# Decoder layer: causal self-attention stages, cross-attention and a quantised convolutional feed-forward

A Trainium2 kernel in raw Bass, and a series of changes to it. Each change is traced through the code, then its result is given.

A loop over four batches runs three attentions in turn, `wide` and `near` (causal, 3 units per head) and `cross` (8 units per head), each over 16 heads in groups of four. Per head the tensor engine makes row scores in banks of `ps`, the vector engine takes their maxima, and `turn_max` and `negate` turn them into negated rows that the sync engine copies beside the queries by DMA. The tensor engine then scores unit by unit into `ps_s`, the scalar engine exponentiates, one of two engines splits each result into high and low parts, and `weigh` sums them into one of two `ps_o` banks, which `store` divides by the denominator. Every hand-over is a counting semaphore: a `Signal` holds a count per batch and an `ahead` credit, and `n` numbers the groups over all batches. `weigh` trails `score` by `lag` units on the tensor queue.

## The inputs

The reference program's inputs, by name, type and shape:

~~~text
x: float32 [4, 512, 256]
ctx_512: float32 [4, 1024, 128]
L0_attn_Wq: float32 [256, 1024]
L0_attn_Wk: float32 [256, 1024]
L0_attn_Wv: float32 [256, 1024]
L0_attn_Wo: float32 [1024, 256]
L0_attn_bo: float32 [256]
L0_xattn_Wk: float32 [256, 256]
L0_xattn_bk: float32 [256]
L0_xattn_Wq: float32 [256, 256]
L0_xattn_bq: float32 [256]
L0_xattn_Wv: float32 [256, 256]
L0_xattn_bv: float32 [256]
L0_xattn_Wck: float32 [128, 256]
L0_xattn_bck: float32 [256]
L0_xattn_Wcq: float32 [256, 256]
L0_xattn_bcq: float32 [256]
L0_xattn_Wcv: float32 [128, 256]
L0_xattn_bcv: float32 [256]
L0_xattn_Wp: float32 [256, 256]
L0_xattn_bp: float32 [256]
L0_ffn_w1: float32 [1024, 256]
L0_ffn_conv_w: float32 [1024, 1, 3]
L0_ffn_conv_b: float32 [1024]
L0_ffn_w2: float32 [256, 1024]
~~~

## The kernel

This version passes the check below. Parts that the changes do not touch are left out, as marked.

~~~python
from contextlib import ExitStack
import concourse.bass as bass
from concourse import mybir
ALU = mybir.AluOpType
ACT = mybir.ActivationFunctionType
AX = mybir.AxisListType
F32 = mybir.dt.float32
F32R = mybir.dt.float32r
BF16 = mybir.dt.bfloat16
F16 = mybir.dt.float16
P = 128
B, S, D = 4, 512, 256
CTX, CD = 1024, 128
H = 16
TT = S // P
KT = D // P
BANK = 512
HID = 1024
HC = HID // P
KL, QH, QL, KH = range(4)
GRP = 4
ROUND = 12582912.0
EPS = 1e-5
NEG = -1.0e30
MAX_ROW = 96
class Signal:
    def __init__(self, sem, per_batch, ahead=0):
        self.sem, self.per_batch, self.ahead = sem, per_batch, ahead
    def wait(self, eng, b, n):
        eng.wait_ge(self.sem, b * self.per_batch + (self.ahead + n))
class Attention:
    def __init__(self, name, dh, keys, causal, lag, ring, by_vector, sem):
        self.name, self.dh, self.keys, self.causal = name, dh, keys, causal
        self.lag, self.ring = lag, ring
        self.scale = dh ** -0.5
        self.wide = dh == 64
        self.kt = keys // P
        self.rows = 2 * dh if self.wide else MAX_ROW
        self.vcols = 3 * dh + 1
        self.ocols = dh + 1 if self.wide else 3 * dh + 1
        if causal:
            self.units = [[(0, 0)], [(1, 0), (3, 384)], [(2, 0)]]
            self.widths = [512, 512, 256]
            self.row_units = [[(3, 0, 0), (2, 1, 0), (0, 1, 384)], [(1, 2, 0)]]
            self.row_at = {0: 0, 1: 1}
            self.max_at = 0
            self.out_at = 2
        else:
            self.units = [[(j, 0)] for j in range(self.kt)]
            self.widths = [512] * self.kt
            self.row_units = [[(i, 2 * (i % 2), 0)] for i in range(TT)]
            self.row_at = {0: 0, 2: 1, 4: 2, 6: 3}
            self.max_at = 1
            self.out_at = 4
        self.U, self.R = len(self.units), len(self.row_units)
        self.by_vector = by_vector
        self.nv = len(by_vector)
        self.np = self.U - self.nv
        self.loads = 4 if self.wide else 2
        U, R = self.U, self.R
        self.loaded = [Signal(sem(f"{name}_loaded{s}"), 4 * 16 * self.loads) for s in range(GRP)]
        self.max_rows = [Signal(sem(f"{name}_max_rows{s}"), 4 * 32) for s in range(GRP)]
        self.row_ready = Signal(sem(f"{name}_row_ready"), H * R)
        self.row_read = Signal(sem(f"{name}_row_read"), H * R, 2)
        self.maxed = Signal(sem(f"{name}_maxed"), H)
        self.max_turned = Signal(sem(f"{name}_max_turned"), H)
        self.negated = Signal(sem(f"{name}_negated"), H)
        self.scored = Signal(sem(f"{name}_scored"), H * U)
        self.exped = Signal(sem(f"{name}_exped"), H * U, 2)
        self.split_v = Signal(sem(f"{name}_split_v"), H * self.nv)
        self.split_p = Signal(sem(f"{name}_split_p"), H * self.np)
        self.summed = Signal(sem(f"{name}_summed"), H * U, ring)
        self.stored = Signal(sem(f"{name}_stored"), H, 2)
    def blocks(self, u):
        out = []
        for j, c in self.units[u]:
            for qt in range(j if self.causal else 0, TT):
                out.append((j, qt, c + (qt - (j if self.causal else 0)) * P))
        return out
def owners(units, who):
    count, out = {}, []
    for n in range(units):
        w = who(n)
        count[w] = count.get(w, 0) + 1
        out.append((w, count[w]))
    return out
def decoder_layer(nc, a, out):
    ctx = ExitStack()
    with ctx:
        def sb(name, shape, dt, scope=ctx):
            return scope.enter_context(nc.sbuf_tensor(name, shape, dt))
        def sem(name):
            return ctx.enter_context(nc.semaphore(name))
        def sig(name, per_batch, ahead=0):
            return Signal(sem(name), per_batch, ahead)
        ident = sb("ident", [P, P], F32)
        identb = sb("identb", [P, P], BF16)
        ones = sb("ones", [P, P], F32)
# ... lines 99 to 110 left out
        xt = sb("xt", [P, KT, S], F32)
        cs = sb("cs", [P, CTX // P, CD], F32)
        ct = sb("ct", [P, CTX], F32)
        x1 = sb("x1", [P, TT, D], F32)
        x2 = sb("x2", [P, TT, D], F32)
# ... lines 116 to 118 left out
        rstd = sb("rstd", [P, TT], F32)
        mx = sb("mx", [P, GRP, TT], F32)
        nm = sb("nm", [TT, GRP, 2, P], F32R)
        rec = sb("rec", [P, 2, TT], F32)
# ... lines 123 to 175 left out
        v16 = sb("v16", [P, H, TT, 49], BF16, vroom)
        vc16 = sb("vc16", [P, H, CTX // P, 49], BF16, vroom)
        vroom.close()
        v_held = sb("v_held", [P, H * TT * 193], BF16)
# ... lines 180 to 186 left out
        sroom = ExitStack()
        qkd = sb("qkd", [P, GRP, S + CTX], F32R, sroom)
        sroom.close()
        s_held = sb("s_held", [P, 8 * 1024], F32)
        del s_held
        vs64 = sb("vs64", [P, GRP, TT, 193], BF16)
        vs64_room = vs64
        yroom = ExitStack()
        r1 = sb("r1", [P, 2, BANK], F32, yroom)
        yroom.close()
        yroom = ExitStack()
        vs16 = sb("vs16", [P, GRP, CTX // P, 49], BF16, yroom)
        yroom.close()
        y1 = sb("y1", [P, TT, H * 64], F32)
        ps = ctx.enter_context(nc.psum_tensor("ps", [P, 4, BANK], F32))
        ps_s = ctx.enter_context(nc.psum_tensor("ps_s", [P, 2, BANK], F32))
        ps_o = ctx.enter_context(nc.psum_tensor("ps_o", [P, 2, BANK], F32))
        near_stack = nc.dram_tensor("near_stack", (H, 48, 2 * S), F32).ap()
        cross_stack = nc.dram_tensor("cross_stack", (H, 48, S + CTX), F32).ap()
        wide = Attention("wide", 64, S, True, 2, 4, (0,), sem)
        near = Attention("near", 16, S, True, 2, 4, (0,), sem)
        cross = Attention("cross", 16, CTX, False, 4, 8, (3, 6), sem)
        wide.v_src, near.v_src, cross.v_src = v64, v16, vc16
        i_loads, i_consts, i_sums, i_total = sem("i_loads"), sem("i_consts"), sem("i_sums"), sem("i_total")
        i_wq, i_turned, i_kept = sem("i_wq"), sem("i_turned"), sem("i_kept")
        x_in, c_in, w_in, wx_in = sig("x_in", 16), sig("c_in", 16), sig("w_in", 48), sig("wx_in", 7 * 16)
        y_out = sig("y_out", 16, 16)
        N1 = 26
        own1 = owners(N1, lambda n: "act" if n < 2 else "dve")
        p1, p1_act, p1_dve = sig("p1", N1), sig("p1_act", 2), sig("p1_dve", 24)
        v_a, v_b, v_c = sig("v_a", 8), sig("v_b", 8), sig("v_c", 8, 2)
        qk_hi = sig("qk_hi", 16)
        x_bo = sig("x_bo", 1, 1)
        N2 = 30
        own2 = owners(N2, lambda n: "act" if n in (0, 2, 4, 6, 10, 11, 20, 21) else "dve")
        p2, p2_act, p2_dve = sig("p2", N2), sig("p2_act", 8), sig("p2_dve", 22)
        st_hi, st_lo = sig("st_hi", 10), sig("st_lo", 10)
# ... lines 224 to 234 left out
        block = ctx.enter_context(nc.Block())
        everyone = (wide, near, cross)
        def q_rows(k, s, rows, lo, hi):
            return qk1[rows, s, 0, lo:hi] if k.wide else qkd[rows, s, lo:hi]
        def k_rows(k, s, rows, lo, hi):
            return qk1[rows, s, 1, lo:hi] if k.wide else qkd[rows, s, S + lo:S + hi]
        def vslots(k):
            return vs64 if k.wide else vs16
        def probs(k):
            return (p_cross, pl_cross) if k is cross else (p_self, pl_self)
        def ysum(k):
            return y1 if k.wide else (y2 if k is near else y3)
        def upper(t):
            return t.bitcast(BF16).rearrange("p (n two) -> p n two", two=2)[:, :, 1]
        def groups(eng, b, body):
            with eng.Fori(0, H // GRP - 1) as g:
                body(g, eng.snap(b * (H // GRP) + g), False)
            body(H // GRP - 1, eng.snap(b * (H // GRP) + (H // GRP - 1)), True)
        def v_dst(m, part):
            t = vc16 if m < 4 else v16
            at = 2 * (m if m < 4 else m - 4)
            return t[:, :, at:at + 2, 16 * part:16 * part + 16].rearrange("p h t d -> p t h d")
        def v_view(m):
            return vrest[:, m % 2, :].rearrange("p (t h d) -> p t h d", t=2, d=16)
        @block.sync
        def _(eng):
# ... lines 261 to 269 left out
            assert len(setup) == SETUP_LOADS
            for dst, src in setup:
                eng.dma_start(dst, src, allow_slow_non_contiguous=True).then_inc(i_loads, 16)
            def load_head(k, s, g):
                done = k.loaded[s].sem
                if k.wide:
                    half, c = slice(64 * (s // 2), 64 * (s // 2) + 64), bass.ds(2 * g + s % 2, 1)
                    at = bass.ds(g * GRP + (2 * (s % 2) + s // 2), 1)
                    for to, frm in ((qk1[0:64, s], qk[half, c, QH::2, :]), (qk1[64:128, s], qk[half, c, QL:, :]),
                                    (qk2[0:64, s], qk[half, c, KL:QL, :])):
                        eng.dma_start(to.bitcast(F32).unsqueeze(1), frm.bitcast(F32)).then_inc(done, 16)
                else:
                    at = bass.ds(g * GRP + s, 1)
                    stack = near_stack if k is near else cross_stack
                    eng.dma_start(qkd[0:48, s, 0:S + k.keys].bitcast(F32),
                                  stack[at].rearrange("a r n -> (a r) n")).then_inc(done, 16)
                eng.dma_start(vslots(k)[:, s, 0:k.kt, :].unsqueeze(1), k.v_src[:, at, :, :]).then_inc(done, 16)
            def max_row(k, s):
                for part in range(2):
                    r = slice(MAX_ROW + part, MAX_ROW + part + 1)
                    to = qk2[r, s, 1, :] if k.wide else qkd[r, s, 0:S]
                    eng.dma_start(to.bitcast(F32).rearrange("o (a n) -> o a n", a=TT),
                                  nm[:, s, part, :].bitcast(F32)).then_inc(k.max_rows[s].sem, 16)
            def attend(k, b):
                for s in range(GRP):
                    load_head(k, s, 0)
                first = [eng.snap(b * k.negated.per_batch + (i + 1)) for i in range(2)]
                for i in range(2):
                    eng.wait_ge(k.negated.sem, first[i])
                    max_row(k, i)
                def body(g, n, last):
                    neg = [eng.snap(n * GRP + (i + 3)) for i in range(GRP)]
                    done = [eng.snap(n * (GRP * k.U) + (k.ring + (i + 1) * k.U)) for i in range(GRP)]
                    for i in range(GRP):
                        if not last or i < GRP - 2:
                            eng.wait_ge(k.negated.sem, neg[i])
                            max_row(k, (i + 2) % GRP)
                        if not last:
                            eng.wait_ge(k.summed.sem, done[i])
                            eng.nop()
                            load_head(k, i, g + 1)
                groups(eng, b, body)
            with eng.Fori(0, B) as b:
                eng.wait_ge(cross.summed.sem, eng.snap(b * cross.summed.per_batch + cross.ring))
                for t, name in ((wv, "L0_attn_Wv"), (wq, "L0_attn_Wq"), (wk, "L0_attn_Wk")):
                    eng.dma_start(t[:], a[name].rearrange("(k p) n -> p k n", p=P)).then_inc(w_in.sem, 16)
                eng.dma_start(xs[:].unsqueeze(1), a["x"][bass.ds(b, 1)].rearrange("a (t p) d -> p a t d", p=P))\
                   .then_inc(x_in.sem, 16)
                eng.dma_start(cs[:].unsqueeze(1), a["ctx_512"][bass.ds(b, 1)].rearrange("a (t p) d -> p a t d", p=P))\
                   .then_inc(c_in.sem, 16)
                vcs = eng.snap(b * v_c.per_batch + (v_c.ahead + 8))
                lo = eng.snap(b * p1_dve.per_batch + 24)
                p1s = eng.snap(b * p1.per_batch + N1)
                eng.wait_ge(p1.sem, p1s)
                eng.nop()
# ... lines 325 to 328 left out
                attend(wide, b)
                sm = eng.snap(b * wide.summed.per_batch + (wide.ring + H * wide.U))
                eng.wait_ge(wide.summed.sem, sm)
                for n, name in (("wxck", "L0_xattn_Wck"), ("wxcv", "L0_xattn_Wcv")):
                    eng.dma_start(wx[n][:], a[name]).then_inc(wx_in.sem, 16)
                for n, name in (("wxq", "L0_xattn_Wq"), ("wxk", "L0_xattn_Wk"), ("wxv", "L0_xattn_Wv"),
                                ("wxcq", "L0_xattn_Wcq"), ("wxp", "L0_xattn_Wp")):
                    eng.dma_start(wx[n][:], a[name].rearrange("(k p) n -> p k n", p=P)).then_inc(wx_in.sem, 16)
                los = [eng.snap(b * st_lo.per_batch + (n + 1)) for n in range(10)]
                for n, (which, c, half) in enumerate(STAGED):
                    s = n % 4
                    eng.wait_ge(st_lo.sem, los[n])
                    stack = near_stack if which in ("q", "k") else cross_stack
                    first = half * S + (S if which in ("k", "ck") else 0)
                    lo_at = 2 if which in ("q", "cq") else 1
                    for r in range(3):
                        eng.dma_start(stack[8 * c:8 * c + 8, 16 * r:16 * r + 16, first:first + S],
                                      stage[:, s, int(r == lo_at), :].bitcast(F32)).then_inc(st_out[s].sem, 16)
                outs = [eng.snap(b * st_out[s].per_batch + st_out[s].ahead + st_out[s].per_batch) for s in range(4)]
                ucs = eng.snap(b * u_c.per_batch + (u_c.ahead + 6))
                for s in range(4):
                    eng.wait_ge(st_out[s].sem, outs[s])
# ... lines 351 to 353 left out
                attend(near, b)
                sm = eng.snap(b * near.summed.per_batch + (near.ring + H * near.U))
                eng.wait_ge(near.summed.sem, sm)
                eng.nop()
                attend(cross, b)
            eng.wait_ge(y_out.sem, y_out.ahead + B * 16)
        @block.tensor
        def _(eng):
# ... lines 362 to 364 left out
            for n in range(8):
# ... lines 366 to 372 left out
                for j in range(4):
                    if n < 4:
                        src = w1q[:, 4 * (n % 2) + j, P * (n // 2):P * (n // 2) + P]
                    else:
                        src = w2q[:, j % 2, P * (2 * (n - 4) + j // 2):P * (2 * (n - 4) + j // 2) + P]
                    mm = eng.transpose(bank[:, j * P:(j + 1) * P], src, identb[:, :])
                mm.then_inc(i_turned, 1)
            eng.wait_ge(i_kept, 8)
            def free(b, own, n, act, dve):
                if n >= 4:
                    who, count = own[n - 4]
                    (act if who == "act" else dve).wait(eng, b, count)
            def turn(bank, src, n=4):
                for j in range(n):
                    mm = eng.transpose(bank[:, j * P:(j + 1) * P], src(j), ident[:, :])
                return mm
            def attend(k, b):
                vs = vslots(k)
                pr, pl = probs(k)
                U, R = k.U, k.R
                def row_unit(n, i, r):
                    if r == 0:
                        eng.wait_ge(k.loaded[i % GRP].sem, (n + (i // GRP + 1)) * (16 * k.loads))
                    eng.wait_ge(k.row_read.sem, n * (GRP * R) + (i * R + r - 1 + k.row_read.ahead))
                    if not k.causal and r == 1 and i:
                        eng.wait_ge(k.negated.sem, n * GRP + i)
                    s = i % GRP
                    for qt, bank, c in k.row_units[r]:
                        spans = [(0, P * (qt + 1))] if k.causal else [(0, BANK), (BANK, BANK)]
                        for x, (k0, w) in enumerate(spans):
                            mm = eng.matmul(ps[:, bank + x, c:c + w], q_rows(k, s, slice(0, k.rows), qt * P, (qt + 1) * P),
                                            k_rows(k, s, slice(0, k.rows), k0, k0 + w), start=True, stop=True)
                        if k.causal:
                            mm = eng.matmul(ps[:, bank, c + qt * P:c + (qt + 1) * P], identb[:, :], mask_q[:, :],
                                            start=False, stop=True, skip_group_check=True)
                    mm.then_inc(k.row_ready.sem, 1)
                def turn_max(n, i):
                    eng.wait_ge(k.maxed.sem, n * GRP + (i + 1))
                    eng.transpose(ps[0:TT, 3, 0:P], mx[:, i % GRP, :], ident[:, :]).then_inc(k.max_turned.sem, 1)
                def score(n, i, u):
                    if u == 0:
                        eng.wait_ge(k.max_rows[i].sem, (n + 1) * 32)
                    eng.wait_ge(k.exped.sem, n * (GRP * U) + (i * U + u - 1 + k.exped.ahead))
                    bank = (i * U + u) % 2
                    rows = slice(0, MAX_ROW + 2)
                    for j, c in k.units[u]:
                        q0 = j * P if k.causal else 0
                        w = S - q0
                        dst = ps_s[:, bank, c:c + w]
                        if k.wide:
                            eng.matmul(dst, qk1[:, i, 1, j * P:(j + 1) * P], qk1[:, i, 0, q0:S],
                                       start=True, stop=False)
                            mm = eng.matmul(dst, qk2[rows, i, 0, j * P:(j + 1) * P], qk2[rows, i, 1, q0:S],
                                            start=False, stop=True)
                        else:
                            mm = eng.matmul(dst, k_rows(k, i, rows, j * P, (j + 1) * P), q_rows(k, i, rows, q0, S),
                                            start=True, stop=True)
                        if k.causal:
                            mm = eng.matmul(ps_s[:, bank, c:c + P], identb[:, :], mask_k[:, :],
                                            start=False, stop=True, skip_group_check=True)
                    mm.then_inc(k.scored.sem, 1)
                def weigh(n, i, u):
                    s = (i * U + u) % k.ring
                    if u in k.by_vector:
                        eng.wait_ge(k.split_v.sem, n * (GRP * k.nv) + (i * k.nv + k.by_vector.index(u) + 1))
                    else:
                        at = [x for x in range(U) if x not in k.by_vector].index(u)
                        eng.wait_ge(k.split_p.sem, n * (GRP * k.np) + (i * k.np + at + 1))
                    if u == 0:
                        eng.wait_ge(k.stored.sem, n * GRP + (i - 1 + k.stored.ahead))
                    hi = upper(pr[:, s, :])
                    blocks = k.blocks(u)
                    for x, (j, qt, c) in enumerate(blocks):
                        dst = ps_o[:, i % 2, qt * k.ocols:(qt + 1) * k.ocols]
                        first = u == 0 and x == 0
                        last = u == U - 1
                        hi_t, lo_t = hi[:, c:c + P], pl[:, s, c:c + P]
                        if k.wide:
                            eng.matmul(dst, hi_t, vs[:, i, j, 0:65], start=first, stop=False, skip_group_check=True)
                            eng.matmul(dst[:, 0:64], hi_t, vs[:, i, j, 65:129], start=False, stop=False,
                                       skip_group_check=True)
                            eng.matmul(dst[:, 0:64], hi_t, vs[:, i, j, 129:193], start=False, stop=False,
                                       skip_group_check=True)
                            eng.matmul(dst, lo_t, vs[:, i, j, 0:65], start=False, stop=False, skip_group_check=True)
                            mm = eng.matmul(dst[:, 0:64], lo_t, vs[:, i, j, 65:129], start=False, stop=last,
                                            skip_group_check=True)
                        else:
                            eng.matmul(dst, hi_t, vs[:, i, j, :], start=first, stop=False, skip_group_check=True)
                            mm = eng.matmul(dst, lo_t, vs[:, i, j, :], start=False, stop=last, skip_group_check=True)
                    mm.then_inc(k.summed.sem, 1)
                n0 = eng.snap(b * (H // GRP))
                for i in range(2):
                    for r in range(R):
                        row_unit(n0, i, r)
                        if i == 1 and r == 0:
                            turn_max(n0, 0)
                def body(g, n, last):
                    for t in range(GRP * U + k.lag):
                        i, u = divmod(t, U)
                        if t < GRP * U:
                            score(n, i, u)
                            if u == k.max_at and (not last or i < GRP - 1):
                                turn_max(n, i + 1)
                            if u in k.row_at and (not last or i < 2):
                                row_unit(n, i + 2, k.row_at[u])
                        if t >= k.lag:
                            weigh(n, (t - k.lag) // U, (t - k.lag) % U)
                groups(eng, b, body)
                k.row_read.wait(eng, b, H * R)
                k.negated.wait(eng, b, H)
            with eng.Fori(0, B) as b:
                for n in range(N1):
                    free(b, own1, n, p1_act, p1_dve)
                    bank = ps[:, n % 4, :]
                    if n < 2:
                        if n == 0:
                            x_in.wait(eng, b, 16)
                        mm = turn(bank, lambda t, n=n: xs[:, t, n * P:(n + 1) * P])
                    elif n < 10:
                        if n == 2:
                            p1_act.wait(eng, b, 2)
                            w_in.wait(eng, b, 48)
                        t, half = divmod(n - 2, 2)
# ... lines 496 to 507 left out
                for n in range(N2):
                    free(b, own2, n, p2_act, p2_dve)
                    bank = ps[:, n % 4, :]
                    if n < 8:
                        if n == 0:
                            wide.stored.wait(eng, b, H)
                        mm = turn(bank, lambda t, n=n: y1[:, t, n * P:(n + 1) * P])
                    elif n < 10:
# ... lines 516 to 539 left out
                    elif n < 22:
                        if n == 20:
                            x1_done.wait(eng, b, 1)
                        mm = turn(bank, lambda t, n=n: x1[:, t, (n - 20) * P:(n - 19) * P])
                    elif n < 26 or n >= 28:
                        if n == 22:
                            p2_act.wait(eng, b, 8)
# ... lines 547 to 562 left out
                attend(near, b)
                near.stored.wait(eng, b, H)
                attend(cross, b)
                for n in range(N3):
                    free(b, own3, n, p3_act, p3_dve)
# ... lines 568 to 611 left out
        def _(eng):
            for k in everyone:
                eng.sem_inc(k.exped.sem, k.exped.ahead)
            eng.sem_inc(y_out.sem, y_out.ahead)
            for n in range(8):
                eng.wait_ge(i_turned, n + 1)
                src = ps[:, n % 4, :].bitcast(BF16)[:, 0:512]
                if n < 4:
                    dst = w1t[:, n // 2, 512 * (n % 2):512 * (n % 2) + 512]
                else:
                    dst = w2t[:, 2 * (n - 4):2 * (n - 4) + 2, :].rearrange("p c n -> p (c n)")
                eng.activation(dst, src, ACT.Copy).then_inc(i_kept, 1)
            def attend(k, b):
                pr, _ = probs(k)
                def body(g, n, last):
                    for i in range(GRP):
                        for u in range(k.U):
                            t = i * k.U + u
                            w = k.widths[u]
                            eng.wait_ge(k.scored.sem, n * (GRP * k.U) + (t + 1))
                            eng.wait_ge(k.summed.sem, n * (GRP * k.U) + (t + 1))
                            eng.activation(pr[:, t % k.ring, 0:w], ps_s[:, t % 2, 0:w], ACT.Exp, scale=k.scale)\
                               .then_inc(k.exped.sem, 1)
                groups(eng, b, body)
            def norm_sd(b, n):
                ln_var.wait(eng, b, n)
                eng.activation(sd[:, :], mv[:, :, 1], ACT.Sqrt, bias=eps[:, 0:1]).then_inc(ln_sd.sem, 1)
            with eng.Fori(0, B) as b:
# ... lines 640 to 642 left out
                def v_mid(v):
                    p1_dve.wait(eng, b, v + 1)
                    t, half = divmod(v, 2)
                    eng.activation(v64[:, 8 * half:8 * half + 8, t, 65:129],
                                   r1[:, v % 2, :].rearrange("p (h d) -> p h d", d=64), ACT.Copy).then_inc(v_b.sem, 1)
# ... lines 648 to 668 left out
                def stage_hi(m, n):
                    which, c, half = STAGED[m]
                    p2.wait(eng, b, n + 1)
                    st_out[m % 4].wait(eng, b, 48 * (m // 4))
                    eng.activation(stage[:, m % 4, 0, :], ps[:, n % 4, :], ACT.Identity,
                                   bias=cols[:, COLS[which], c:c + 1]).then_inc(st_hi.sem, 1)
                def v_parts(m):
                    if m < 6:
                        u_f.wait(eng, b, m + 1)
                        eng.activation(v_dst(m, 0), v_view(m), ACT.Copy).then_inc(u_a.sem, 1)
                    if m:
                        u_r.wait(eng, b, m)
                        eng.activation(v_dst(m - 1, 1), v_view(m - 1), ACT.Copy).then_inc(u_b.sem, 1)
# ... lines 682 to 695 left out
                attend(near, b)
                attend(cross, b)
                for n in (0, 1):
                    p3.wait(eng, b, n + 1)
# ... lines 700 to 707 left out
                def silu(c):
                    conved.wait(eng, b, c + 1)
                    eng.activation(ht[:, c, :], conv[:, c % 2, :], ACT.Silu).then_inc(silued.sem, 1)
                    silued.wait(eng, b, c + 1)
                    maxed.wait(eng, b, c - 1)
                    eng.activation(habs[:, c % 2, :], ht[:, c, :], ACT.Abs).then_inc(absed.sem, 1)
# ... lines 714 to 727 left out
        def _(eng):
            for k in everyone:
                eng.sem_inc(k.row_read.sem, k.row_read.ahead)
                eng.sem_inc(k.stored.sem, k.stored.ahead)
            eng.sem_inc(maxed.sem, maxed.ahead)
            eng.memset(eps[:, :], EPS)
            eng.drain()
# ... lines 735 to 749 left out
            def attend(k, b):
                pr, pl = probs(k)
                U, R = k.U, k.R
                y = ysum(k)
                def row_max(n, i, r):
                    eng.wait_ge(k.row_ready.sem, n * (GRP * R) + (i * R + r + 1))
                    for qt, bank, c in k.row_units[r]:
                        w = P * (qt + 1) if k.causal else CTX
                        src = ps[:, bank:bank + 2, :].rearrange("p a n -> p (a n)") if not k.causal else ps[:, bank, :]
                        op = eng.tensor_reduce(mx[:, i % GRP, qt:qt + 1], src[:, c:c + w], AX.X, ALU.max)
                    op.then_inc(k.row_read.sem, 1)
                    if r == R - 1:
                        eng.drain().then_inc(k.maxed.sem, 1)
                def negate(n, i):
                    eng.wait_ge(k.max_turned.sem, n * GRP + (i + 1))
                    src = ps[0:TT, 3, 0:P]
                    s = i % GRP
                    eng.tensor_scalar(nm[:, s, 0, :], src, -1.0, None, ALU.mult)
                    eng.drain()
                    eng.scalar_tensor_tensor(out=nm[:, s, 1, :], in0=src, scalar=-1.0,
                                             in1=nm[:, s, 0, :].bitcast(F32), op0=ALU.mult, op1=ALU.subtract)\
                       .then_inc(k.negated.sem, 1)
                def split(n, i, u):
                    t = i * U + u
                    w = k.widths[u]
                    eng.wait_ge(k.exped.sem, n * (GRP * U) + (t + 1 + k.exped.ahead))
                    s = t % k.ring
                    eng.tensor_tensor(pl[:, s, 0:w], pr[:, s, 0:w], upper(pr[:, s, 0:w]), ALU.subtract)\
                       .then_inc(k.split_v.sem, 1)
                def store(g, n, i):
                    eng.wait_ge(k.summed.sem, n * (GRP * U) + ((i + 1) * U + k.ring))
                    o = ps_o[:, i % 2, 0:TT * k.ocols].rearrange("p (t c) -> p t c", c=k.ocols)
                    eng.reciprocal(rec[:, i % 2, :], o[:, :, k.ocols - 1])
                    if not k.wide:
                        eng.tensor_reduce(osum[:, i % 2, :, :], o[:, :, 0:48].rearrange("p t (a d) -> p t d a", a=3),
                                          AX.X, ALU.add)
                    eng.drain()
                    src = o[:, :, 0:64] if k.wide else osum[:, i % 2, :, :]
                    h = g * GRP + (2 * (i % 2) + i // 2 if k.wide else i)
                    eng.tensor_tensor(y[:, :, bass.ds(h * k.dh, k.dh)], src,
                                      rec[:, i % 2, :].unsqueeze(2).broadcast_to([P, TT, k.dh]), ALU.mult)\
                       .then_inc(k.stored.sem, 1)
                n0 = eng.snap(b * (H // GRP))
                for i in range(2):
                    for r in range(R):
                        row_max(n0, i, r)
                        if i == 1 and r == 0:
                            negate(n0, 0)
                def body(g, n, last):
                    for i in range(GRP):
                        for u in range(U):
                            if u == k.max_at and (not last or i < GRP - 1):
                                negate(n, i + 1)
                            if u in k.row_at and (not last or i < 2):
                                row_max(n, i + 2, k.row_at[u])
                            if u in k.by_vector:
                                split(n, i, u)
                            if u == k.out_at and i:
                                store(g, n, i - 1)
                    store(g, n, GRP - 1)
                groups(eng, b, body)
            def norm(b, x, nth):
                for t in range(TT):
                    eng.bn_stats(stats[:, t, :], x[:, t, :])
                eng.drain()
                for t in range(TT):
                    op = eng.bn_aggr(mv[:, t, :], stats[:, t, :])
                op.then_inc(ln_var.sem, 1)
                ln_sd.wait(eng, b, nth)
                eng.reciprocal(rstd[:, :], sd[:, :])
                eng.drain()
                for t in range(TT):
                    op = eng.tensor_scalar(x[:, t, :], x[:, t, :], mv[:, t, 0:1], rstd[:, t:t + 1],
                                           ALU.subtract, ALU.mult)
                return op
            def scales(src, n, out_scale):
                eng.tensor_scalar(mc[:, :], src, 1e-5, None, ALU.max)
                eng.drain()
                eng.reciprocal(inv[:, :], mc[:, :])
                eng.tensor_scalar(out_scale[:, :], mc[:, :], wscale[:, n:n + 1], 1.0 / 127.0, ALU.mult, ALU.mult)
                eng.drain()
                eng.tensor_scalar(inv[:, :], inv[:, :], 127.0, None, ALU.mult)
                eng.drain()
            with eng.Fori(0, B) as b:
# ... lines 834 to 853 left out
                eng.memset(qkd[0:96].bitcast(F32), 0.0)
                eng.memset(qkd[96:128, :, S:S + CTX].bitcast(F32), 1.0)
                x_bo.wait(eng, b, 1)
                for n in (8, 9):
# ... lines 858 to 863 left out
                def stage_lo(m, n):
                    which, c, half = STAGED[m]
                    st_hi.wait(eng, b, m + 1)
                    eng.scalar_tensor_tensor(out=stage[:, m % 4, 1, :], in0=ps[:, n % 4, :],
                                             scalar=cols[:, COLS[which], c:c + 1],
                                             in1=stage[:, m % 4, 0, :].bitcast(F32), op0=ALU.add,
                                             op1=ALU.subtract).then_inc(p2_dve.sem, 1)
                    eng.drain().then_inc(st_lo.sem, 1)
                def v_rest(m, n):
                    p2.wait(eng, b, n + 1)
                    u_c.wait(eng, b, m - 1)
                    eng.tensor_tensor(vrest[:, m % 2, :].rearrange("p (t d) -> p t d", t=2),
                                      ps[:, n % 4, :].rearrange("p (t d) -> p t d", t=2),
                                      rows[:, 3 if m < 4 else 2, :].unsqueeze(1).broadcast_to([P, 2, D]), ALU.add)\
                       .then_inc(p2_dve.sem, 1)
                    eng.drain().then_inc(u_f.sem, 1)
                    u_a.wait(eng, b, m + 1)
                    eng.tensor_tensor(v_view(m), v_view(m), v_dst(m, 0), ALU.subtract).then_inc(u_r.sem, 1)
# ... lines 882 to 891 left out
                attend(near, b)
                attend(cross, b)
                eng.drain()
                eng.tensor_tensor(y2[:], y2[:], y3[:], ALU.add).then_inc(y_sum.sem, 1)
# ... lines 896 to 916 left out
                for t in range(TT):
                    op = eng.tensor_scalar(diag[:, t, :], ident[:, :], d1[:, t:t + 1], None, ALU.mult)
                op.then_inc(diag_done.sem, 1)
                def convolve(c):
                    mid.wait(eng, b, c + 1)
                    for tap, at in ((0, 0), (2, 2)):
                        op = eng.scalar_tensor_tensor(out=conv[:, c % 2, :], in0=hpad[:, c % 3, at:at + S],
                                                      scalar=convw[:, c, tap:tap + 1], in1=conv[:, c % 2, :],
                                                      op0=ALU.mult, op1=ALU.add)
                        if tap == 0:
                            eng.drain()
                    op.then_inc(conved.sem, 1)
                def largest(c):
                    absed.wait(eng, b, c + 1)
                    if c == 0:
                        eng.tensor_copy(hmax[:, :], habs[:, 0, :])
                    else:
                        eng.tensor_tensor(hmax[:, :], hmax[:, :], habs[:, c % 2, :], ALU.max)
                    eng.drain().then_inc(maxed.sem, 1)
# ... lines 936 to 952 left out
                for t in range(TT):
                    op = eng.tensor_scalar(diag[:, t, :], ident[:, :], inv[:, t:t + 1], None, ALU.mult)
                op.then_inc(diag_done.sem, 1)
                p3_act.wait(eng, b, 6)
# ... lines 957 to 976 left out
        def _(eng):
# ... lines 978 to 993 left out
            def attend(k, b):
                pr, pl = probs(k)
                def body(g, n, last):
                    for i in range(GRP):
                        for u in range(k.U):
                            if u in k.by_vector:
                                continue
                            t = i * k.U + u
                            w = k.widths[u]
                            s = t % k.ring
                            eng.wait_ge(k.exped.sem, n * (GRP * k.U) + (t + 1 + k.exped.ahead))
                            eng.tensor_tensor(pl[:, s, 0:w], pr[:, s, 0:w], upper(pr[:, s, 0:w]), ALU.subtract)\
                               .then_inc(k.split_p.sem, 1)
                groups(eng, b, body)
# ... lines 1008 to 1033 left out
SETUP_LOADS = 13
CONSTS = 1
STAGED = [("ck", 0, 0), ("ck", 0, 1), ("ck", 1, 0), ("ck", 1, 1), ("q", 0, 0), ("k", 0, 0), ("q", 1, 0),
          ("k", 1, 0), ("cq", 0, 0), ("cq", 1, 0)]
COLS = {"q": 0, "k": 1, "cq": 2, "ck": 3}
_INS = ['x', 'ctx_512', 'L0_attn_Wq', 'L0_attn_Wk', 'L0_attn_Wv', 'L0_attn_Wo', 'L0_attn_bo', 'L0_xattn_Wk',
# ... lines 1040 to 1042 left out
def kernel(**inputs):
# ... lines 1044 to 1048 left out
    for name in _INS:
        x = np.ascontiguousarray(inputs[name])
        arrays[f"in_{name}"] = x
        aps[name] = nc.dram_tensor(f"in_{name}", x.shape, mybir.dt.from_np(x.dtype), kind="ExternalInput").ap()
    out = nc.dram_tensor("out_y", (B, S, D), F32, kind="ExternalOutput").ap()
# ... lines 1054 to 1057 left out
~~~

## The check

Each version is built for the chip and then run in the instruction-level simulator with its race detector on. The run must end, and the outputs must be finite and agree with the reference within bounds. A version can fail by a data race (a PSUM bank conflict among them), a semaphore race, a deadlock, NaN or inf, wrong values, a read of memory that it has not written, or a refusal by the build. The simulator fills memory that was never written with NaN and refuses most reads of bytes that still belong to an earlier tile.

## Change 1, to the kernel above

~~~diff
--- before.py
+++ after.py
@@ -205,7 +205,7 @@
         cross_stack = nc.dram_tensor("cross_stack", (H, 48, S + CTX), F32).ap()
         wide = Attention("wide", 64, S, True, 2, 4, (0,), sem)
         near = Attention("near", 16, S, True, 2, 4, (0,), sem)
-        cross = Attention("cross", 16, CTX, False, 4, 8, (3, 6), sem)
+        cross = Attention("cross", 16, CTX, False, 4, 8, (1, 4, 7), sem)
         wide.v_src, near.v_src, cross.v_src = v64, v16, vc16
         i_loads, i_consts, i_sums, i_total = sem("i_loads"), sem("i_consts"), sem("i_sums"), sem("i_total")
         i_wq, i_turned, i_kept = sem("i_wq"), sem("i_turned"), sem("i_kept")
@@ -293,17 +293,15 @@
             def attend(k, b):
                 for s in range(GRP):
                     load_head(k, s, 0)
-                first = [eng.snap(b * k.negated.per_batch + (i + 1)) for i in range(2)]
-                for i in range(2):
-                    eng.wait_ge(k.negated.sem, first[i])
-                    max_row(k, i)
+                k.negated.wait(eng, b, 1)
+                max_row(k, 0)
                 def body(g, n, last):
-                    neg = [eng.snap(n * GRP + (i + 3)) for i in range(GRP)]
+                    neg = [eng.snap(n * GRP + (i + 2)) for i in range(GRP)]
                     done = [eng.snap(n * (GRP * k.U) + (k.ring + (i + 1) * k.U)) for i in range(GRP)]
                     for i in range(GRP):
-                        if not last or i < GRP - 2:
+                        if not last or i < GRP - 1:
                             eng.wait_ge(k.negated.sem, neg[i])
-                            max_row(k, (i + 2) % GRP)
+                            max_row(k, (i + 1) % GRP)
                         if not last:
                             eng.wait_ge(k.summed.sem, done[i])
                             eng.nop()
~~~

The diff sets `cross.by_vector` to `(1, 4, 7)` and makes the sync engine's `attend` issue `max_row` one head ahead of the current one instead of two, with the `negated` waits shifted to match. Two things are to be checked: whether every `score` wait on `max_rows` can be met without a circular wait, and whether `split_v` and `split_p` are counted alike by `weigh` and both splitting engines.

In `cross`, `score(n, i, 0)` awaits `(n + 1) * 32` on `max_rows[i]`, two DMAs of 16 per `max_row`. Step i of the sync `body` awaits `n * GRP + (i + 2)` on `negated`, then calls `max_row(k, (i + 1) % GRP)`. That count comes from `negate(n, i + 1)`, fed by `turn_max` at tensor step t = 8i + 1. The sync wait before it, for head i - 1's sums, needs `weigh` at t = 8i + 3. Both precede t = 8i + 8, where `score(n, i + 1, 0)` stands. For the causal attentions the three steps are 3i, 3i + 1 and 3i + 3. No wait closes a circle, and each slot gets four `max_row` calls per batch.

`(1, 4, 7)` makes `nv` 3 and `np` 5. The vector engine's `split` adds one to `split_v` at units 1, 4 and 7; the `split_p` loop skips those and adds one at 0, 2, 3, 5 and 6. `weigh` awaits `i * k.nv + k.by_vector.index(u) + 1` or `i * k.np + at + 1`, the unit's rank in the same ascending order. Each split needs a score issued four steps before its `weigh`.

Verdict: it passes the check.

Result: the version passed the check.

## Change 2, to the kernel above

~~~diff
--- before.py
+++ after.py
@@ -50,7 +50,8 @@
             self.widths = [512] * self.kt
             self.row_units = [[(i, 2 * (i % 2), 0)] for i in range(TT)]
             self.row_at = {0: 0, 2: 1, 4: 2, 6: 3}
-            self.max_at = 1
+            self.max_at = 5
+            self.neg_at = 5
             self.out_at = 4
         self.U, self.R = len(self.units), len(self.row_units)
         self.by_vector = by_vector
~~~

The diff moves `max_at` of the non-causal attention from unit 1 to unit 5 and adds an attribute `neg_at`. Two things are to be checked: whether bank 3 of `ps` is free of unread row scores when `turn_max` writes it, and whether the `negated` count that `row_unit` awaits at `r == 1` can be reached before the tensor engine issues the `turn_max` behind it.

`row_units` puts units 1 and 3 of a `cross` head in banks 2 and 3. At unit 2 of head i the tensor engine writes head i + 2's unit 1 there, and `turn_max(n, i + 1)` now follows at unit 5. That call awaits only `maxed` for head i + 1, and the `row_read` wait of the row unit at unit 4 covers head i + 2's unit 0 but not its unit 1. Nothing there proves bank 3 read, so this is a fault, but it stands behind an earlier stop.

In the first group's head 0, the tensor engine reaches `row_unit(n, 2, 1)` at unit 2 and awaits `negated` at `n * GRP + i`, which is 2. Only the opening `negate(n0, 0)` has counted, so it is 1. The second comes from `negate(n, 1)`, which the vector engine runs at unit 5. That engine stops at unit 2 in `row_max(n, 2, 1)`, awaiting `row_ready` at 10: eight from the opening and one from `row_unit(n, 2, 0)` make 9. The tenth belongs to the blocked row unit, and `turn_max(n, 1)` is behind it too. `neg_at` is read nowhere in these paths, and the two engines wait on each other.

Verdict: it deadlocks.

Result: the version deadlocked.

~~~text
DeadlockException: Deadlock detected!
simulate(): machine quiescent with 11 timeline(s) still parked — deadlock:
  Core 0: PE waits for DVE, DVE waits for PE.
  The program has branches, so an instruction said to be still to come may never run.
  Core 0: PE is stuck at I-2482 (Matmult, kernel.py:404): cross_negated (Sem150) is 1 and must be >= 2. DVE I-5608 (TensorScalarPtr, kernel.py:770) adds 1 on each pass of its loop, and DVE is stuck in that loop at I-5638; 7 more instructions would add to it.
  Core 0: DVE is stuck at I-5638 (TensorReduce, kernel.py:760): cross_row_ready (Sem146) is 9 and must be >= 10. PE I-2400 (Matmult, kernel.py:404) adds 1 on each pass of its loop, and PE is stuck in that loop at I-2482; 31 more instructions would add to it.
[cut]
~~~

## Change 3, on top of change 1

~~~diff
--- before.py
+++ after.py
@@ -44,13 +44,15 @@
             self.row_units = [[(3, 0, 0), (2, 1, 0), (0, 1, 384)], [(1, 2, 0)]]
             self.row_at = {0: 0, 1: 1}
             self.max_at = 0
+            self.neg_at = 0
             self.out_at = 2
         else:
             self.units = [[(j, 0)] for j in range(self.kt)]
             self.widths = [512] * self.kt
             self.row_units = [[(i, 2 * (i % 2), 0)] for i in range(TT)]
             self.row_at = {0: 0, 2: 1, 4: 2, 6: 3}
-            self.max_at = 1
+            self.max_at = 5
+            self.neg_at = 5
             self.out_at = 4
         self.U, self.R = len(self.units), len(self.row_units)
         self.by_vector = by_vector
@@ -392,8 +394,6 @@
                     if r == 0:
                         eng.wait_ge(k.loaded[i % GRP].sem, (n + (i // GRP + 1)) * (16 * k.loads))
                     eng.wait_ge(k.row_read.sem, n * (GRP * R) + (i * R + r - 1 + k.row_read.ahead))
-                    if not k.causal and r == 1 and i:
-                        eng.wait_ge(k.negated.sem, n * GRP + i)
                     s = i % GRP
                     for qt, bank, c in k.row_units[r]:
                         spans = [(0, P * (qt + 1))] if k.causal else [(0, BANK), (BANK, BANK)]
@@ -406,7 +406,12 @@
                     mm.then_inc(k.row_ready.sem, 1)
                 def turn_max(n, i):
                     eng.wait_ge(k.maxed.sem, n * GRP + (i + 1))
-                    eng.transpose(ps[0:TT, 3, 0:P], mx[:, i % GRP, :], ident[:, :]).then_inc(k.max_turned.sem, 1)
+                    if k.causal:
+                        dst = ps[0:TT, 3, 0:P]
+                    else:
+                        eng.wait_ge(k.stored.sem, n * GRP + (i - 1 + k.stored.ahead))
+                        dst = ps_o[0:TT, i % 2, 384:384 + P]
+                    eng.transpose(dst, mx[:, i % GRP, :], ident[:, :]).then_inc(k.max_turned.sem, 1)
                 def score(n, i, u):
                     if u == 0:
                         eng.wait_ge(k.max_rows[i].sem, (n + 1) * 32)
@@ -462,19 +467,20 @@
                 for i in range(2):
                     for r in range(R):
                         row_unit(n0, i, r)
-                        if i == 1 and r == 0:
-                            turn_max(n0, 0)
+                turn_max(n0, 0)
                 def body(g, n, last):
                     for t in range(GRP * U + k.lag):
                         i, u = divmod(t, U)
                         if t < GRP * U:
                             score(n, i, u)
-                            if u == k.max_at and (not last or i < GRP - 1):
+                            if u == k.max_at and k.causal and (not last or i < GRP - 1):
                                 turn_max(n, i + 1)
                             if u in k.row_at and (not last or i < 2):
                                 row_unit(n, i + 2, k.row_at[u])
                         if t >= k.lag:
                             weigh(n, (t - k.lag) // U, (t - k.lag) % U)
+                        if t < GRP * U and u == k.max_at and not k.causal and (not last or i < GRP - 1):
+                            turn_max(n, i + 1)
                 groups(eng, b, body)
                 k.row_read.wait(eng, b, H * R)
                 k.negated.wait(eng, b, H)
@@ -760,7 +766,7 @@
                         eng.drain().then_inc(k.maxed.sem, 1)
                 def negate(n, i):
                     eng.wait_ge(k.max_turned.sem, n * GRP + (i + 1))
-                    src = ps[0:TT, 3, 0:P]
+                    src = ps[0:TT, 3, 0:P] if k.causal else ps_o[0:TT, i % 2, 384:384 + P]
                     s = i % GRP
                     eng.tensor_scalar(nm[:, s, 0, :], src, -1.0, None, ALU.mult)
                     eng.drain()
@@ -791,12 +797,11 @@
                 for i in range(2):
                     for r in range(R):
                         row_max(n0, i, r)
-                        if i == 1 and r == 0:
-                            negate(n0, 0)
+                negate(n0, 0)
                 def body(g, n, last):
                     for i in range(GRP):
                         for u in range(U):
-                            if u == k.max_at and (not last or i < GRP - 1):
+                            if u == k.neg_at and k.causal and (not last or i < GRP - 1):
                                 negate(n, i + 1)
                             if u in k.row_at and (not last or i < 2):
                                 row_max(n, i + 2, k.row_at[u])
@@ -804,6 +809,8 @@
                                 split(n, i, u)
                             if u == k.out_at and i:
                                 store(g, n, i - 1)
+                            if u == k.neg_at and not k.causal and (not last or i < GRP - 1):
+                                negate(n, i + 1)
                     store(g, n, GRP - 1)
                 groups(eng, b, body)
             def norm(b, x, nth):
~~~

For the non-causal attention, the diff puts the transposed maxima in spare `ps_o` columns, moves `turn_max` and `negate` to unit 5, and drops `row_unit`'s `negated` wait; every opening `turn_max` follows both heads' row units. Two things are to be checked: whether the `stored` wait keeps the transpose clear of live sums in its `ps_o` bank, and whether `negate` finishes reading before `weigh` reuses that bank.

At unit 5 of head i, `turn_max(n, i + 1)` writes columns 384 to 511 of `ps_o` bank (i + 1) % 2. Its wait is `n * GRP + i + 2` on `stored`, which starts at 2, so heads through i - 1 are stored. Head i - 1 was that bank's last user; head i sums in the other bank, and head i + 1 starts at t = 8i + 12. The Trainium skill's page "PSUM — Partial Sum Buffer" has a group's first matmul clear written bits over the whole bank in the quadrants it writes, and no open group is there to lose them. For i > 0 `store(g, n, i - 1)` stands at vector unit 4 and needs tensor work only through t = 8i + 4, so the wait is met; at i = 0 the store awaited ends the previous group's `body`.

`negate` reads that bank at vector unit 5; `negated` rises on its second reader, behind a drain after the first. The sync engine awaits that count before `max_row`, `score(n, i + 1, 0)` awaits those DMAs, and `weigh(n, i + 1, 0)` follows four steps later in order. The dropped wait guarded bank 3 for `cross` maxima that no longer go there; causal row units use banks 0 to 2.

Verdict: it passes the check.

Result: the version passed the check.
